# A change to a kernel

A Trainium2 kernel in raw Bass. Each change is traced through the code before it is run; then its result is given, and at the end why.

## The inputs

The reference program's inputs, by name, type and shape:

~~~text
x: float32 [8, 512, 256]
ctx_1024: float32 [8, 64, 256]
mask_Bx1x1xS2_ff0: float32 [8, 1, 1, 64]
L0_xattn_wq: float32 [256, 256]
L0_xattn_bq: float32 [256]
L0_xattn_wk: float32 [256, 256]
L0_xattn_bk: float32 [256]
L0_xattn_wv: float32 [256, 256]
L0_xattn_bv: float32 [256]
L0_xattn_wo: float32 [256, 256]
L0_xattn_bo: float32 [256]
L0_ffn_w_router: float32 [256]
L0_ffn_w_block: float32 [256, 256]
L1_xattn_Wq: float32 [256, 256]
L1_xattn_bq: float32 [256]
L1_xattn_Wk: float32 [256, 256]
L1_xattn_bk: float32 [256]
L1_xattn_Wv: float32 [256, 256]
L1_xattn_bv: float32 [256]
L1_xattn_Wo: float32 [256, 256]
L1_xattn_bo: float32 [256]
L1_ffn_gate_w: float32 [8, 256]
L1_ffn_gate_up_proj: float32 [8, 2048, 256]
L1_ffn_down_proj: float32 [8, 256, 1024]
~~~

## The kernel

This version passes the check below. Parts that the changes do not touch are left out, as marked.

~~~python
from contextlib import ExitStack
import numpy as np
import concourse.bass as bass
from concourse import mybir
P = 128
B, S, D = 8, 512, 256
SK = 64
H, DH = 16, 16
T = B * S
# ... lines 10 to 15 stand in the diff
NG = NPAIR // GP
KEEP = int(S * 0.75)
E, F = 8, 1024
FC = F // P
TOPK = 2
TT = 256
MINT = 2
PAD = TT
CAP = T + MINT * TT
NTMAX = T * TOPK // TT + MINT * E
ROW = D + E + 1
NEG = -1.0e9
EPS = 1e-5
SCALE = float(DH) ** -0.5
# ... lines 30 to 36 stand in the diff
def build(nc, x_in, ctxT_in, maskr_in, maskc_in, w_in, bcol_in, bv_in, bo_in, wb_in, wr_in, gate_in, gu_in, dn_in,
          const_in, sel_in, tok_in, pad_in, zero_in, out):
    f32, f32r, bf16, i32 = mybir.dt.float32, mybir.dt.float32r, mybir.dt.bfloat16, mybir.dt.int32
    ALU, ACT, AX = mybir.AluOpType, mybir.ActivationFunctionType, mybir.AxisListType
    slots = nc.dram_tensor("slots", [E * CAP, ROW], f32).ap()
    ctx = ExitStack()
    ds = bass.ds
    NB2 = 2 * B
# ... lines 45 to 48 left out
    def asf(ap):
        return ap.bitcast(f32)
    with ctx:
        bank = [ctx.enter_context(nc.psum_tensor(f"bank{i}", [P, 512], f32)) for i in range(8)]
        ident = sb("ident", [P, P], f32)
        bounds = sb("bounds", [1, E + 1 + E], i32)
        w_lay, k_lay = [None, None], [None, None]
        with ExitStack() as early:
            w_lay[0] = [sb(f"w0{p}", [P, 4, KD, D], f32r, early) for p in "hl"]
            k_lay[0] = [sb(f"k0{p}", [P, KD, B * SK], f32r, early) for p in "hl"]
        graw = sb("graw", [P, KD, 2 * F], f32)
        draw = sb("draw", [P, FC, D], f32)
        att = ExitStack()
        with att:
            a = lambda name, shape, dt, c=att: sb(name, shape, dt, c)
            x = a("x", [P, T // P, D], f32)
            const = a("const", [P, C_N], f32)
            tokid = a("tokid", [P, T // P], i32)
            sel = a("sel", [P, (NPAIR + 1) * P], f32r)
            mrow = sel[:, NPAIR * P:]
            trib = a("trib", [P, P], bf16)
            oneb = a("oneb", [P, P], bf16)
            epst = a("epst", [P, 1], f32)
            w_lay[1] = [a(f"w1{p}", [P, 4, KD, D], f32r) for p in "hl"]
# ... lines 73 to 79 stand in the diff
            mkc = a("mkc", [P, B], f32)
            mkb = [a(f"mkb{p}", [P, 1], f32) for p in range(2)]
            xn = a("xn", [P, TJ, D], f32)
            x2 = [a(f"x2{p}", [P, TJ, ROW], f32) for p in range(2)]
# ... lines 84 to 90 stand in the diff
            wrh = a("wrh", [P, KD, P], f32r)
            wrl = a("wrl", [P, KD, P], f32r)
            gt = a("gt", [P, KD, E], f32)
            keep = a("keep", [P, 2, TJ], f32)
            sc = a("sc", [P, TJ, 1], f32)
            lg = a("lg", [P, TJ, E], f32)
            m1 = a("m1", [P, TJ], f32)
            rank = a("rank", [P, TJ, E], f32)
            pick = a("pick", [P, TJ, E], f32)
            pickb = a("pickb", [P, TJ, E], bf16)
            es = a("es", [P, TJ, E], f32)
            ex = a("ex", [P, TJ, E], f32)
# ... lines 103 to 109 stand in the diff
            ci = a("ci", [P, 2, E + 1], i32)
            with ExitStack() as raw:
                craw = a("craw", [P, KD * B * 2 * SK], f32, raw)
                wraw = [a(f"wraw{l}", [P, 4, KD, D], f32, raw) for l in range(2)]
                selraw = a("selraw", [P, (NPAIR + 1) * P], f32, raw)
                mraw = a("mraw", [P, B * SK], f32, raw)
# ... lines 116 to 118 left out
            pr = a("pr", [P, NPAIR, S], f32)
            rec = a("rec", [P, 2, TJ, 2 * GP], f32)
            cf = a("cf", [P, TJ, D], f32)
            ch = a("ch", [P, KD, S], f32r)
            cl = a("cl", [P, KD, S], f32r)
            with ExitStack() as routing:
# ... lines 125 to 130 stand in the diff
            cmp2 = a("cmp2", [P, TJ, P], bf16)
            with ExitStack() as cx:
                chi = a("chi", [P, KD * B * 2 * SK], f32r, cx)
# ... lines 134 to 146 stand in the diff
            scattered = [g.scattered0, g.scattered1]
            block = att.enter_context(nc.Block())
            def pipeline(eng, step):
                def loop(n0, layer, side):
                    with eng.Fori(0, 2) as i:
                        for par in range(2):
                            step(i * 2 + (n0 + par), par, layer, layer, layer, side, side)
                step(0, 0, 0, 0, 0, None, None)
                step(1, 1, 0, 0, 0, "ffn", None)
                loop(2, 0, "ffn")
                step(6, 0, 0, 0, 1, "ffn", "ffn")
                step(7, 1, 0, 1, 1, "ffn", "ffn")
                step(8, 0, 1, 1, 1, "ffn", "ffn")
                step(9, 1, 1, 1, 1, "moe", "ffn")
                loop(10, 1, "moe")
                step(14, 0, 1, 1, None, "moe", "moe")
                step(15, 1, 1, None, None, "moe", "moe")
            def tiles(n, layer, j=0, w=TJ):
# ... lines 165 to 170 stand in the diff
                eng.wait_ge(g.bounds_ok, 1)
                with eng.Fori(0, E // 2) as e:
                    r = eng.value_load(bounds[0:1, ds(e * 2 + (E + 1 + half), 1)], min_val=0, max_val=E * CAP - PAD)
                    eng.dma_start(slots[ds(r, PAD), :], pad_in[0:PAD, :]).then_inc(g.pads, 16)
            @block.sync
            def _(sp):
                sp.dma_start(wraw[0][:], w_in[0]).then_inc(g.w0_in, 16)
                sp.dma_start(bcol[:], bcol_in).then_inc(g.w0_in, 16)
                for b in range(2):
                    sp.dma_start(x[:, b * TJ:(b + 1) * TJ, :],
                                 x_in[b * S:(b + 1) * S, :].rearrange("(t p) d -> p t d", p=P)).then_inc(g.x0_in, 16)
                sp.dma_start(wraw[1][:], w_in[1]).then_inc(g.w2_in, 16)
                sp.dma_start(wbraw[:], wb_in).then_inc(g.w1_in, 16)
                sp.dma_start(wrraw[:], wr_in).then_inc(g.w1_in, 16)
                sp.dma_start(bo[:], bo_in).then_inc(g.w1_in, 16)
                sp.dma_start(gt[:], gate_in).then_inc(g.w1_in, 16)
                sp.dma_start(tokid[:], tok_in).then_inc(g.w1_in, 16)
                for b in range(2, B):
                    sp.dma_start(x[:, b * TJ:(b + 1) * TJ, :],
                                 x_in[b * S:(b + 1) * S, :].rearrange("(t p) d -> p t d", p=P)).then_inc(g.x_in, 16)
# ... lines 191 to 204 stand in the diff
            def _(pool):
                pool.memset(mm[:].bitcast(i32), 0)
                pool.memset(mkr[:].bitcast(i32), 0)
                pool.memset(mx[:], 0.0)
                pool.memset(oneb[:], 1.0)
                pool.memset(epst[:], EPS).then_inc(g.pool_ready, 1)
                def keys(n, par, layer):
                    if isinstance(n, int) and n == 0:
                        pool.wait_ge(g.k_lo, 2 * KD)
                        pool.wait_ge(g.v_done, 2 * B)
# ... lines 215 to 228 stand in the diff
                                       v_lay[layer][:, ds(n - layer * B, 1), :, :].rearrange("p o a d -> p (o a) d").unsqueeze(2).to_broadcast([P, NPAIR, 2, DH]),
                                       const[:, C_HALF:C_HALF + 2].unsqueeze(1).unsqueeze(3).to_broadcast([P, NPAIR, 2, DH]),
                                       ALU.mult).then_inc(g.kblk, 1)
                def update(m, par):
                    xb, n2 = x[:, tiles(m, 0), :], x2[par][:, :, 0:D]
                    pool.wait_ge(g.keep_ok, m + 1)
                    pool.wait_ge(g.gelu, m * 2 + 2)
                    pool.tensor_tensor(n2, n2, keep[:, 1, :].unsqueeze(2).to_broadcast([P, TJ, D]), ALU.mult).then_inc(g.x_skip1, 1)
                    pool.tensor_tensor(gl[:], gl[:], keep[:, 0, :].unsqueeze(2).to_broadcast([P, TJ, D]), ALU.mult).then_inc(g.x_skip1, 1)
                    pool.wait_ge(g.x_skip1, m * 2 + 1)
                    pool.sem_inc(g.passed_p, 1)
                    pool.tensor_tensor(xb, xb, n2, ALU.add).then_inc(g.x_skip, 1)
                    pool.wait_ge(g.x_skip, m + 1)
                    pool.sem_inc(g.passed_p, 1)
                    pool.tensor_tensor(xb, xb, gl[:], ALU.add).then_inc(g.ffn_x, 1)
                def add_bo(n, layer):
                    pool.wait_ge(g.xn_ready, n + 1)
                    xb = x[:, tiles(n, layer), :]
                    pool.sem_inc(g.passed_p, 1)
                    pool.tensor_tensor(xb, xb, bo[:, layer, :].unsqueeze(1).to_broadcast([P, TJ, D]), ALU.add).then_inc(g.x_bo, 1)
                def scatter(m, par):
                    pool.wait_ge(g.slot_ok, m - (B - 1))
                    pool.wait_ge(g.xrow_ok, m - (B - 1))
                    pool.sem_inc(g.passed_p, 1)
                    for kk in range(TOPK):
# ... lines 254 to 256 left out
                    pool.wait_ge(scattered[par], (m - (B + par)) * (TOPK * TJ * 8) + TOPK * TJ * 16)
                    pool.sem_inc(g.rows_left, 1)
# ... lines 259 to 264 left out
                def step(n, par, cur, nxt, nn, side, prev):
                    if nxt is not None:
                        keys(n + 1, 1 - par, nxt)
                    if prev == "ffn":
                        update(n - 2, par)
                    if prev == "moe":
                        pool.wait_ge(g.padded, E * 16)
                        scatter(n - 2, par)
                    if nn is not None:
                        add_bo(n + 2, nn)
# ... lines 275 to 278 left out
            def _(act):
                act.preload_act_table_set("natural_log_exp_and_others")
                act.dma_start(craw[:], ctxT_in).then_inc(g.w0_in, 16)
                act.dma_start(const[:], const_in).then_inc(g.const_in, 16)
# ... lines 283 to 287 left out
                def rstd(c, t):
                    act.wait_ge(g.stats, c + 1)
                    act.activation(rs[:, 0, t], mv[:, t, 1], ACT.Ln, bias=epst[:, 0:1]).then_inc(g.ln_act, 1)
                    act.wait_ge(g.ln_act, c + 1)
                    act.activation(rs[:, 1, t], rs[:, 0, t], ACT.Exp, scale=-0.5).then_inc(g.rstd_act, 1)
                def normed(n, c, layer, t0=0):
                    act.wait_ge(g.rstd, c + 1)
                    act.sem_inc(g.passed_a, 1)
                    for j in range(TJ):
                        ins = act.activation(xn[:, j, :], xt(n, layer, j), ACT.Identity, bias=rs[:, 4, t0 + j:t0 + j + 1],
                                             scale=rs[:, 3, t0 + j:t0 + j + 1])
                    ins.then_inc(g.xn_ready, 1)
                def normed2(m, par, side, c, first):
                    act.wait_ge(g.rstd, c + 1)
                    if side == "moe":
# ... lines 303 to 306 left out
                    act.sem_inc(g.passed_a, 1)
                    for j in range(TJ):
                        t = slice(TJ + j, TJ + j + 1)
                        ins = act.activation(x2[par][:, j, 0:D], xt(m, layer_of(side), j), ACT.Identity, bias=rs[:, 4, t], scale=rs[:, 3, t])
# ... lines 311 to 315 left out
                def x2T_hi(m, side):
                    if side == "moe":
                        act.wait_ge(g.ffn_x, B)
                    for c in range(KD):
                        act.wait_ge(g.x2T_ps, m * KD + (c + 1))
                        act.activation(xh[:, c, :] if side == "ffn" else x2T[:, c, :], bank[4 + c][:], ACT.Copy).then_inc(g.x2T_hi, 1)
# ... lines 322 to 328 stand in the diff
                def exps(n, par, layer, pairs):
                    for p in pairs:
                        act.wait_ge(g.st_ps, n * NPAIR + (p + 1))
                        act.activation(pr[:, p, :], bank[4 + p % 2][:], ACT.Exp, scale=SCALE,
                                       bias=mkb[par][:, 0:1] if layer else 0.0).then_inc(g.exp_done, 1)
                def ctx_hi(n):
                    for c in range(KD):
                        act.wait_ge(g.cT_ps, n * KD + (c + 1))
                        act.activation(ch[:, c, :], bank[6 + c][:], ACT.Copy).then_inc(g.ctx_hi, 1)
                def gelu(m, first):
                    if not first:
                        act.wait_ge(g.ffn_x, m)
                    for i, u in enumerate((1, 0)):
# ... lines 342 to 357 left out
                rstd(0, slice(0, 2 * TJ))
                normed(0, 0, 0)
                for layer in range(2):
# ... lines 361 to 366 left out
                    for c in range(KD):
                        act.wait_ge(g.kv_ps, layer * (KD + B) + c + 1)
                        act.activation(k_lay[layer][0][:, c, :], bank[c][:], ACT.Identity,
                                       bias=bcol[:, layer, 1, c:c + 1]).then_inc(g.k_hi, 1)
# ... lines 371 to 374 left out
                act.sem_inc(g.exp_done, 2)
                act.wait_ge(g.mask_ready, 1)
                def step(n, par, cur, nxt, nn, side, prev):
                    exps(n, par, cur, (0, 1))
                    if nxt is not None:
                        xT(n + 1)
                    exps(n, par, cur, (2, 3))
                    rstd(n + 1, slice(0 if nn is not None else TJ, 2 * TJ if side else TJ))
                    if nxt is not None:
                        q_hi(n + 1, 1 - par, nxt)
                    if prev == "moe":
                        ex_(n - 2)
                    exps(n, par, cur, (4, 5))
                    exps(n, par, cur, (6, 7))
                    if side:
                        normed2(n - 1, 1 - par, side, n + 1, prev != side or isinstance(n, int) and n == 2)
                    if nn is not None:
                        normed(n + 2, n + 1, nn)
                    if side:
                        x2T_hi(n - 1, side)
                    ctx_hi(n)
                    if nxt is not None:
                        m_hi(n + 1)
                    if side == "ffn":
                        srow_copy(n - 1)
                        gelu(n - 1, prev is None)
                pipeline(act, step)
                rstd(NB2 + 1, slice(TJ, 2 * TJ))
                ex_(NB2 - 2)
                normed2(NB2 - 1, 1, "moe", NB2 + 1, False)
                x2T_hi(NB2 - 1, "moe")
                ex_(NB2 - 1)
# ... lines 407 to 418 stand in the diff
                def wts(layer, i, cols=slice(None)):
                    return [[w_lay[layer][p][:, i, k, cols] for k in range(KD)] for p in range(2)]
                def transposes(src, b0, done):
                    for c in range(KD):
                        for j in range(TJ):
                            ins = pe.transpose(bank[b0 + c][:, j * P:(j + 1) * P], src[:, j, c * P:(c + 1) * P], ident[:])
# ... lines 425 to 431 left out
                def q_proj(n, layer):
                    pe.wait_ge(g.xT_lo, n * KD + KD)
                    for c in range(KD):
                        wh, wl = wts(layer, 0, slice(c * P, (c + 1) * P))
                        three(bank[c][:], wh, wl, chunks(xh), chunks(xl)).then_inc(g.q_ps, 1)
                def maxima(n, par, layer, units):
# ... lines 438 to 461 stand in the diff
                        pe.matmul(bank[4 + p % 2][:], sel[:, p * P:(p + 1) * P], mm[:], start=False, stop=True).then_inc(g.st_ps, 1)
                def values(n, par, i):
                    pe.wait_ge(g.exp_done, n * NPAIR + (GP * (i + 1) + 2))
                    if i >= 2:
                        pe.wait_ge(g.ctx_f, n * NG + (i - 1))
                    W = 2 * (DH + 1)
# ... lines 468 to 472 left out
                    ins.then_inc(g.pv_ps, 1)
                def ctx_T(n):
                    pe.wait_ge(g.ctx_f, n * NG + NG)
                    transposes(cf, 6, g.cT_ps)
                def out_proj(n, layer):
                    pe.wait_ge(g.ctx_lo, n * KD + KD)
                    wh, wl = wts(layer, 3)
                    for u in range(2):
                        for t in range(2):
                            j = slice((2 * u + t) * P, (2 * u + t + 1) * P)
                            ins = three(bank[u][:, t * D:(t + 1) * D], chunks(ch, j), chunks(cl, j), wh, wl)
                        ins.then_inc(g.o_ps, 1)
                def ffn_mm(m):
                    for u in (1, 0):
                        if u == 0:
                            pe.wait_ge(g.srow, m + 1)
                        for t in range(2):
                            j = slice((2 * u + t) * P, (2 * u + t + 1) * P)
                            ins = three(bank[2 + u][:, t * D:(t + 1) * D], chunks(xh, j), chunks(xl, j), chunks(wbh), chunks(wbl))
                        ins.then_inc(g.f_ps, 1)
                def router(m):
                    pe.wait_ge(g.x2T_lo, m * KD + KD)
                    three(bank[2][:], chunks(wrh), chunks(wrl), chunks(xh), chunks(xl)).then_inc(g.srow_ps, 1)
# ... lines 496 to 524 left out
                for layer in range(2):
# ... lines 526 to 528 left out
                    cview = lambda t: [t[:, k * B * 2 * SK:(k + 1) * B * 2 * SK].rearrange("p (b r s) -> p b r s", r=2, s=SK)[:, :, 0, :] for k in range(KD)]
                    for c in range(KD):
                        wh, wl = wts(layer, 1, slice(c * P, (c + 1) * P))
                        three(bank[c][:], wh, wl, cview(chi), cview(clo)).then_inc(g.kv_ps, 1)
                    wh, wl = wts(layer, 2)
                    for b in range(B):
                        if layer or b >= 4:
                            pe.wait_ge(g.v_done, layer * B + b - 3)
                        dup = lambda t: [t[:, (k * B + b) * 2 * SK:(k * B + b + 1) * 2 * SK] for k in range(KD)]
                        three(bank[4 + b % 4][:, 0:D], dup(chi), dup(clo), wh, wl).then_inc(g.kv_ps, 1)
                pe.wait_ge(g.k_lo, 2 * KD)
                tr(0)
# ... lines 541 to 546 stand in the diff
                def step(n, par, cur, nxt, nn, side, prev):
                    pe.wait_ge(g.q_lo, n * KD + KD)
                    scores(n, par, (0, 1))
                    pe.wait_ge(g.x_new, n * 2 + 1)
                    if nxt is not None:
                        tr(n + 1)
                    scores(n, par, (2, 3))
                    if prev == "ffn":
                        pe.wait_ge(g.score, n - 1)
                    values(n, par, 0)
                    if nxt is not None:
                        q_proj(n + 1, nxt)
                    scores(n, par, (4, 5))
                    values(n, par, 1)
                    if prev == "ffn":
                        count(n - 2)
                    if prev == "moe":
                        positions(n - 2)
                    scores(n, par, (6, 7))
# ... lines 566 to 571 stand in the diff
                            pe.wait_ge(g.slot_read, n - B - 1)
                        maxima(n + 1, 1 - par, nxt, (0, 1))
                    values(n, par, 2)
                    if nxt is not None:
                        maxima(n + 1, 1 - par, nxt, (2, 3))
                    values(n, par, 3)
                    if nxt is not None:
                        maxima(n + 1, 1 - par, nxt, (4, 5))
                    if side:
                        tr2(n - 1, 1 - par)
                    if nxt is not None:
                        maxima(n + 1, 1 - par, nxt, (6, 7))
                    if side == "moe" and nxt is None:
                        gates(n - 1)
                    ctx_T(n)
                    if nxt is not None:
                        maxima_T(n + 1)
                        pe.wait_ge(g.q_lo, (n + 1) * KD + KD)
                    out_proj(n, cur)
                    if side and nxt is not None:
                        pe.wait_ge(g.m_lo, n + 2)
                    if side == "ffn":
# ... lines 594 to 596 left out
                    if side == "moe" and nxt is not None:
                        gates(n - 1)
                pipeline(pe, step)
                positions(NB2 - 2)
                tr2(NB2 - 1, 1)
# ... lines 602 to 605 left out
            def _(v):
                tri8 = const[:, C_TRI8:C_TRI8 + E * E].rearrange("p (e f) -> p e f", f=E)
                NROUTE = 13
                def stats(c, groups):
# ... lines 610 to 614 left out
                    v.sem_inc(g.passed_v, 1)
# ... lines 616 to 619 left out
                def newton(c, t):
                    v.wait_ge(g.rstd_act, c + 1)
                    v.tensor_tensor(rs[:, 2, t], rs[:, 1, t], rs[:, 1, t], ALU.mult).then_inc(g.newton, 1)
                    v.wait_ge(g.newton, c * 4 + 1)
                    v.scalar_tensor_tensor(rs[:, 2, t], mv[:, t, 1], EPS, rs[:, 2, t], ALU.add, ALU.mult).then_inc(g.newton, 1)
                    v.wait_ge(g.newton, c * 4 + 2)
                    v.tensor_scalar(rs[:, 2, t], rs[:, 2, t], -0.5, 1.5, ALU.mult, ALU.add).then_inc(g.newton, 1)
                    v.wait_ge(g.newton, c * 4 + 3)
                    v.tensor_tensor(rs[:, 3, t], rs[:, 1, t], rs[:, 2, t], ALU.mult).then_inc(g.newton, 1)
                    v.wait_ge(g.newton, c * 4 + 4)
                    v.scalar_tensor_tensor(rs[:, 4, t], mv[:, t, 0], -1.0, rs[:, 3, t], ALU.mult, ALU.mult).then_inc(g.rstd, 1)
                def lo(b0, hi, low, src, i, done):
                    for c in range(KD):
                        v.wait_ge(src, i * KD + (c + 1))
                        v.tensor_tensor(low[:, c, :], bank[b0 + c][:], asf(hi[:, c, :]), ALU.subtract).then_inc(done, 1)
# ... lines 635 to 642 stand in the diff
                        v.wait_ge(g.s_ps, n * TJ * KD + (u + 1))
                        v.tensor_reduce(mx[:, j, c * HH:(c + 1) * HH], bank[2 + c][:].rearrange("p (h k) -> p h k", k=SK),
# ... lines 645 to 651 stand in the diff
                                           ALU.mult, ALU.subtract).then_inc(g.m_lo, 1)
                def ctx_f(n, i):
                    v.wait_ge(g.pv_ps, n * NG + (i + 1))
                    o = bank[6 + i % 2][:, 0:TJ * GP * 2 * (DH + 1)].rearrange("p (t h c) -> p t h c", h=2 * GP, c=DH + 1)
                    v.reciprocal(rec[:, i % 2, :, :], o[:, :, :, DH]).then_inc(g.rec_done, 1)
                    v.wait_ge(g.rec_done, n * NG + (i + 1))
                    w = 2 * GP * DH
                    v.tensor_tensor(cf[:, :, i * w:(i + 1) * w].rearrange("p t (h c) -> p t h c", c=DH), o[:, :, :, 0:DH],
                                    rec[:, i % 2, :, :].unsqueeze(3).to_broadcast([P, TJ, 2 * GP, DH]), ALU.mult).then_inc(g.ctx_f, 1)
                def x_up(n, layer):
                    v.wait_ge(g.x_bo, n + 1)
                    for u in range(2):
                        v.wait_ge(g.o_ps, n * 2 + (u + 1))
                        xb = x[:, tiles(n, layer, 2 * u, 2), :]
                        v.tensor_tensor(xb, bank[u][:].rearrange("p (t d) -> p t d", t=2), xb, ALU.add).then_inc(g.x_new, 1)
# ... lines 667 to 669 left out
                def compare(m):
                    v.wait_ge(g.score, m + 1)
                    for j in range(TJ):
                        w = (j + 1) * P
                        v.tensor_scalar(cmp1[:, j, 0:w], srow[:, 0:w], sc[:, j, :], None, ALU.is_lt)
                        if j < TJ - 1:
                            v.tensor_scalar(cmp1[:, j, w:S], srow[:, w:S], sc[:, j, :], None, ALU.is_le)
                        ins = v.scalar_tensor_tensor(cmp2[:, j, :], srow[:, w - P:w], sc[:, j, :],
                                                     const[:, C_TRI:C_TRI + P], ALU.is_equal, ALU.mult)
# ... lines 679 to 686 left out
                def gating(m, par):
# ... lines 688 to 690 left out
                    v.tensor_tensor(es[:], lg[:], m1[:].unsqueeze(2).to_broadcast([P, TJ, E]), ALU.subtract).then_inc(g.lg_sb, 1)
# ... lines 692 to 698 left out
                    v.tensor_scalar(pickb[:], rank[:], float(TOPK), None, ALU.is_lt).then_inc(g.sel_b, 1)
                    dep(v.tensor_scalar(pick[:], rank[:], float(TOPK), None, ALU.is_lt), m, 7)
                def weights(m, par):
# ... lines 702 to 706 left out
                    v.tensor_copy(x2[par][:, :, D + E].bitcast(i32), tokid[:, tiles(m, 1)]).then_inc(g.xrow_ok, 1)
                def slots_of(m, par):
# ... lines 709 to 711 left out
                    v.tensor_tensor(run[:], run[:], bank[3][:, TJ * E:(TJ + 1) * E], ALU.add).then_inc(g.slot_read, 1)
# ... lines 713 to 717 left out
                v.sem_inc(g.x_new, 1)
                v.sem_inc(g.max_done, 2)
                v.sem_inc(g.rows_left, 2)
# ... lines 721 to 723 left out
                v.tensor_tensor(w_lay[0][1][:], wraw[0][:], asf(w_lay[0][0][:]), ALU.subtract).then_inc(g.w_lo, 1)
# ... lines 725 to 731 left out
                v.tensor_copy(run[:], const[:, C_BASE:C_BASE + E]).then_inc(g.v_ready, 1)
                v.wait_ge(g.w_hi, 2)
                v.tensor_tensor(w_lay[1][1][:], wraw[1][:], asf(w_lay[1][0][:]), ALU.subtract).then_inc(g.w_lo, 1)
                for layer in range(2):
                    for c in range(KD):
                        v.wait_ge(g.k_hi, layer * KD + c + 1)
                        v.scalar_tensor_tensor(k_lay[layer][1][:, c, :], bank[c][:], bcol[:, layer, 1, c:c + 1],
                                               asf(k_lay[layer][0][:, c, :]), ALU.add, ALU.subtract).then_inc(g.k_lo, 1)
# ... lines 740 to 752 left out
                v.tensor_scalar(mkc[:], mkc[:], NEG, None, ALU.mult).then_inc(g.setup, 1)
                v.wait_ge(g.setup, 1)
                for r in (0, 32):
                    last = v.tensor_copy(mkr[r:r + 1, :], mraw[r:r + 1, :])
                last.then_inc(g.setup, 1)
                v.wait_ge(g.setup, 2)
                v.tensor_tensor(mkr[32:33, :], mraw[32:33, :], asf(mkr[32:33, :]), ALU.subtract).then_inc(g.mask_ready, 1)
# ... lines 760 to 763 left out
                def step(n, par, cur, nxt, nn, side, prev):
                    if side:
                        v.wait_ge(g.x_new, n * 2 + 1)
                    stats(n + 1, ([(n + 2, nn, 0)] if nn is not None else []) + ([(n - 1, layer_of(side), TJ)] if side else []))
                    if prev == "ffn":
                        score(n - 2)
                    if nxt is not None:
                        lo(0, xh, xl, g.xT_hi, n + 1, g.xT_lo)
                    newton(n + 1, slice(0 if nn is not None else TJ, 2 * TJ if side else TJ))
                    ctx_f(n, 0)
                    if prev == "ffn":
                        compare(n - 2)
                    if prev == "moe":
                        gating(n - 2, par)
                    if nxt is not None:
                        q_lo(n + 1, 1 - par, nxt)
                    ctx_f(n, 1)
                    if prev == "ffn":
                        keeps(n - 2)
                    if prev == "moe":
                        slots_of(n - 2, par)
                        weights(n - 2, par)
                    if nxt is not None:
                        maxes(n + 1, (0, 1))
                    ctx_f(n, 2)
                    if nxt is not None:
                        maxes(n + 1, (2, 3))
                    ctx_f(n, 3)
                    if nxt is not None:
                        maxes(n + 1, (4, 5, 6, 7))
                        maxes_twice(n + 1)
                    if side == "moe" and nxt is None:
                        gating(n - 1, 1 - par)
                    lo(6, ch, cl, g.ctx_hi, n, g.ctx_lo)
                    if nxt is not None:
                        m_lo(n + 1)
                    if side == "ffn":
                        lo(4, xh, xl, g.x2T_hi, n - 1, g.x2T_lo)
                    x_up(n, cur)
                pipeline(v, step)
                v.wait_ge(g.x_new, NB2 * 2 + 1)
# ... lines 805 to 830 left out
        moe(nc, sb, sem, bank, ident, bounds, graw, draw, g.graw_in, scattered, g.pads, slots, gu_in, dn_in, out)
def moe(nc, sb, sem, bank, ident, bounds, graw, draw, graw_in, scattered, pads, slots, gu_in, dn_in, out):
    f32, f32r, i32 = mybir.dt.float32, mybir.dt.float32r, mybir.dt.int32
    ALU, ACT = mybir.AluOpType, mybir.ActivationFunctionType
    ds = bass.ds
# ... lines 836 to 838 left out
    with ExitStack() as m:
# ... lines 840 to 858 left out
        def experts(eng, tile):
            def expert(e, par, more):
                lo = eng.value_load(bounds[0:1, ds(e, 1)], min_val=0, max_val=NTMAX - MINT)
                hi = eng.value_load(bounds[0:1, ds(e + 1, 1)], min_val=MINT, max_val=NTMAX)
# ... lines 863 to 871 left out
        def _(sp):
            for s in scattered:
                sp.wait_ge(s, B // 2 * TOPK * TJ * 16)
            sp.wait_ge(pads, E * 16)
            def tile(t, e, lo, par, more):
                sp.wait_ge(g.x_read, t + 1)
                row = nc.s_assert_within(e * CAP + (t - lo) * TT, 0, E * CAP - TT,
                                         skip_runtime_bounds_check_because="an expert has at most CAP / TT tiles")
                sp.dma_start(xs[:], slots[ds(row, TT), :].rearrange("(s p) r -> p s r", p=P)).then_inc(g.x_in, 16)
            experts(sp, tile)
            last = sp.value_load(bounds[0:1, E:E + 1], min_val=MINT, max_val=NTMAX)
            sp.wait_ge(g.x_read, last + 1)
            sp.dma_start(xs[:], slots[0:TT, :].rearrange("(s p) r -> p s r", p=P)).then_inc(g.x_in, 16)
        @block.gpsimd
        def _(pool):
            pool.sem_inc(g.y_free, 1)
            last = pool.value_load(bounds[0:1, E:E + 1], min_val=MINT, max_val=NTMAX)
            with pool.Fori(0, last) as t:
                pool.wait_ge(g.y_ok, t + 2)
                pool.sem_inc(g.passed, 1)
                for s in range(SJ):
                    pool.indirect_dma_start(out, bass.IndirectOffsetOnAxis(ap=tk[:, s, :], axis=0),
                                            y[:, s, :], None, compute_op=ALU.add).then_inc(g.added, 16)
                pool.wait_ge(g.added, t * (SJ * 16) + SJ * 16)
                pool.sem_inc(g.y_free, 1)
        @block.scalar
        def _(act):
            def piece(c, par):
                act.activation(inner(gw[par][0], c), inner(graw, c), ACT.Copy)
                act.activation(dw[par][0][:, c, :], draw[:, c, :], ACT.Copy).then_inc(g.w_hi, 1)
            def load(e):
                act.dma_start(graw[:], gu_in[ds(e, 1)].rearrange("o p k f -> p (o k) f")).then_inc(g.w_in, 16)
                act.dma_start(draw[:], dn_in[ds(e, 1)].rearrange("o p k f -> p (o k) f")).then_inc(g.w_in, 16)
# ... lines 905 to 930 left out
            act.wait_ge(graw_in, 32)
# ... lines 932 to 934 left out
            act.dma_start(graw[:], gu_in[1]).then_inc(g.w_in, 16)
            act.dma_start(draw[:], dn_in[1]).then_inc(g.w_in, 16)
# ... lines 937 to 977 left out
        def _(v):
            v.sem_inc(g.x_read, 1)
            v.sem_inc(g.y_ok, 1)
            v.sem_inc(g.h_f, NB)
            def piece(n, c, par):
                v.wait_ge(g.w_hi, n + (c + 1))
                v.tensor_tensor(inner(gw[par][1], c), inner(graw, c), inner(gw[par][0], c).bitcast(f32), ALU.subtract)
                v.tensor_tensor(dw[par][1][:, c, :], draw[:, c, :], dw[par][0][:, c, :].bitcast(f32), ALU.subtract).then_inc(g.w_lo, 1)
            def xT(t):
                v.wait_ge(g.xT_hi, t + 1)
                v.tensor_tensor(xl[:], bank[0][:], xh[:].bitcast(f32), ALU.subtract).then_inc(g.xT_lo, 1)
                v.tensor_copy(meta[0][:], xs[:, :, D:ROW]).then_inc(g.x_read, 1)
            def h_f(t, f):
                v.wait_ge(g.silu, t * FC + (f + 1))
                v.tensor_tensor(hf[f % 4][:], bank[2 + f % NB][:, TT:2 * TT], sg[f % 2][:], ALU.mult).then_inc(g.h_f, 1)
            def h_lo(t, f):
                v.wait_ge(g.h_hi, t * FC + (f + 1))
                v.tensor_tensor(hl[:, f, :], hf[f % 4][:], hh[:, f, :].bitcast(f32), ALU.subtract).then_inc(g.h_lo, 1)
            def tile(t, e, lo, par, more):
# ... lines 997 to 1012 left out
                v.tensor_copy(wt[:], meta[1][:, :, ds(e, 1)]).then_inc(g.wt_ok, 1)
                v.wait_ge(g.wt_ok, t + 1)
                v.wait_ge(g.y_ps, t + 1)
                for s in range(SJ):
                    ins = v.tensor_scalar(y[:, s, :], bank[6][:, s * D:(s + 1) * D], wt[:, s, :], None, ALU.mult)
                ins.then_inc(g.y_ok, 1)
            for c in range(FC):
                piece(0, c, 0)
            xT(0)
            experts(v, tile)
def _constants():
    c = np.zeros((P, C_N), np.float32)
# ... lines 1025 to 1031 stand in the diff
        if r % 32 < H:
            n, h = (r % 32) // 2, (r % 32) % 2
            sel[r, n, h * SK:(h + 1) * SK] = 1
    sel[0, NPAIR] = sel[32, NPAIR] = 1
    e = np.arange(E + 1)
    c[:, C_TRI8:C_TRI8 + (E + 1) * E] = (np.arange(E)[None, :] < e[:, None]).reshape(1, -1)
    c[:, C_BASE:C_BASE + E] = np.arange(E) * CAP
    tok = (np.arange(T // P)[None, :] * P + p[:, None]).astype(np.int32)
    pad = np.zeros((MINT * TT, ROW), np.float32)
    pad[:, ROW - 1] = (T + np.arange(MINT * TT)).astype(np.int32).view(np.float32)
    return c, sel.reshape(P, -1), tok, pad, np.zeros((MINT * TT, D), np.float32)
def kernel(**inputs):
    import concourse.bacc as bacc
    from concourse.bass_utils import run_bass_kernel_spmd
    i = {k: np.asarray(v) for k, v in inputs.items()}
    def rows(w):
        return np.ascontiguousarray(w.reshape(-1, P, w.shape[-1]).transpose(1, 0, 2))
    w = [[rows(i[f"L0_xattn_w{n}"].T) for n in "qkvo"], [rows(i[f"L1_xattn_W{n}"]) for n in "qkvo"]]
    bias = lambda n: np.stack([i[f"L{l}_xattn_b{n}"] for l in range(2)])
    bcol = np.stack([bias("q"), bias("k")], 1).reshape(2, 2, KD, P).transpose(3, 0, 1, 2)
    every = lambda v: np.broadcast_to(v[None], (P,) + v.shape)
    ctxT = rows(i["ctx_1024"].reshape(B * SK, D).T).reshape(P, KD, B, 1, SK).repeat(2, axis=3).reshape(P, -1)
    mask = i["mask_Bx1x1xS2_ff0"].reshape(B, SK)
    router = rows(np.broadcast_to(i["L0_ffn_w_router"][:, None], (D, P)))
    gu = i["L1_ffn_gate_up_proj"].transpose(0, 2, 1).reshape(E, KD, P, 2 * F).transpose(0, 2, 1, 3)
    dn = i["L1_ffn_down_proj"].transpose(0, 2, 1).reshape(E, FC, P, D).transpose(0, 2, 1, 3)
    const, sel, tok, pad, zero = _constants()
    arrays = dict(
        x_in=i["x"].reshape(T, D), ctxT_in=ctxT, maskr_in=mask.reshape(1, B * SK), maskc_in=np.concatenate([mask.T, mask.T]),
        w_in=np.stack([np.stack(l, 1) for l in w]), bcol_in=bcol, bv_in=every(bias("v")), bo_in=every(bias("o")),
        wb_in=rows(i["L0_ffn_w_block"]), wr_in=router, gate_in=rows(i["L1_ffn_gate_w"].T),
        gu_in=gu, dn_in=dn, const_in=const, sel_in=sel, tok_in=tok, pad_in=pad, zero_in=zero)
# ... lines 1064 to 1070 left out
~~~

## The check

Each version is built for the chip and then run in the instruction-level simulator with its race detector on. The run must end, and the outputs must be finite and agree with the reference within bounds. A version can fail by a data race, a semaphore race, a deadlock, NaN or inf, wrong values, a read of memory that it has not written, or a refusal by the build. The simulator fills memory that was never written with NaN and refuses most reads of bytes that still belong to an earlier tile. The race detector takes semaphore waits and drains, with what follows from them, as order. Queue order serves between TensorE's matmuls and transposes, except in the row-tile case below; on another engine it does not order a compute instruction's write after an earlier compute instruction's read, whatever the distance. It also counts as data races, when nothing orders them, two engines on one PSUM bank and 32-partition quadrant, reads included; two matmuls from different row tiles of one tiling mode into one bank and quadrant; and two Pool instructions in which different Q7 cores both read or both write the same 16 partitions, the cores being counted from each operand's start partition. A wait on an engine's compute instruction covers its earlier compute instructions. Most reads of SBUF or PSUM bytes last written under another tensor's name are refused, padding included.

## Change 1, to the kernel above

~~~diff
--- before.py
+++ after.py
@@ -10,6 +10,7 @@
 TJ = S // P
 KD = D // P
 HH = H // KD
+QH = HH // 2
 NPAIR = H // 2
 PH = NPAIR // 2
 GP = 2
@@ -30,7 +31,7 @@
 C_ID = 0
 C_TRI = C_ID + P
 C_BD = C_TRI + P
-C_HALF = C_BD + HH
+C_HALF = C_BD + QH
 C_TRI8 = C_HALF + 2
 C_BASE = C_TRI8 + (E + 1) * E
 C_N = C_BASE + E
@@ -73,7 +74,8 @@
             k_lay[1] = [a(f"k1{p}", [P, KD, B * SK], f32r) for p in "hl"]
             v_lay = [a(f"v{l}", [P, B, NPAIR, DH], f32) for l in range(2)]
             bcol = a("bcol", [P, 2, 2, KD], f32)
-            kb = [a(f"kb{p}", [P, 2, KD, HH * SK], f32r) for p in range(2)]
+            kt = a("kt", [P, 2, KD, QH * SK], f32r)
+            kb = [a(f"kb{p}", [P, 2, KD, 2, QH * SK], f32r) for p in range(2)]
             vb = [a(f"vb{p}", [P, NPAIR, 2, DH + 1], f32) for p in range(2)]
             mkr = a("mkr", [P, B * SK], f32r)
             bo = a("bo", [P, 2, D], f32)
@@ -84,7 +86,7 @@
             st = a("st", [P, 2 * TJ, 6], f32)
             mv = a("mv", [P, 2 * TJ, 2], f32)
             rs = a("rs", [P, 5, 2 * TJ], f32)
-            mx = a("mx", [P, TJ, P], f32)
+            mx = a("mx", [P, TJ + 1, P // 2], f32)
             mm = a("mm", [P, S], f32r)
             wbh = a("wbh", [P, KD, D], f32r)
             wbl = a("wbl", [P, KD, D], f32r)
@@ -103,7 +105,6 @@
             sm = a("sm", [P, 2, TJ], f32)
             run = a("run", [P, E], f32)
             slot = a("slot", [P, TJ, E], f32)
-            s2 = a("s2", [P, TOPK, TJ, E], f32)
             sf = a("sf", [P, TOPK, TJ], f32)
             si = [a(f"si{p}", [P, TOPK, TJ], i32) for p in range(2)]
             cn = a("cn", [P, 4, E + 1], f32)
@@ -125,6 +126,7 @@
                 x2T = a("x2T", [P, KD, S], f32, routing)
                 r1 = a("r1", [P, TJ, E, E], f32, routing)
                 r2 = a("r2", [P, TJ, E, E], f32, routing)
+                s2 = a("s2", [P, TOPK, TJ, E], f32, routing)
             gl = a("gl", [P, TJ, D], f32)
             srow = a("srow", [P, S], f32)
             cmp1 = a("cmp1", [P, TJ, S], bf16)
@@ -134,13 +136,12 @@
                 clo = a("clo", [P, KD * B * 2 * SK], f32r, cx)
             xh = a("xh", [P, KD, S], f32r)
             xl = a("xl", [P, KD, S], f32r)
-            qh = [a(f"qh{p}", [P, KD, S], f32r) for p in range(2)]
-            ql = [a(f"ql{p}", [P, KD, S], f32r) for p in range(2)]
+            qq = [a(f"qq{p}", [P, KD, 2, S], f32r) for p in range(2)]
             g = type("Sems", (), {k: sem(k) for k in (
                 "x0_in x_in const_in w0_in w1_in w2_in pool_ready setup v_ready mask_ready c_hi w_hi "
                 "w_lo kv_ps k_hi k_lo v_done bn stats ln_act rstd_act newton rstd xn_ready x2_ready "
                 "xT_ps xT_hi xT_lo x2T_ps x2T_hi x2T_lo q_ps q_hi q_lo s_ps max_done max_twice mT_ps m_hi m_lo "
-                "st_ps exp_done pv_ps rec_done ctx_f cT_ps ctx_hi ctx_lo o_ps x_bo x_new kblk passed_v passed_a "
+                "st_ps exp_done pv_ps rec_done ctx_f cT_ps ctx_hi ctx_lo o_ps x_bo x_new kb_in kblk passed_v passed_a "
                 "passed_p ones f_ps gelu srow_ps srow sc_ps score cmp cnt_ps keep_ok x_skip1 x_skip ffn_x lg_ps lg_sb exps "
                 "sel_b pos_ps slot_read slot_ok xrow_ok rows_left scattered0 scattered1 x_out bounds_ok route counts "
                 "wb_hi graw_in padded pads").split()})
@@ -165,6 +166,8 @@
                 return ds(n * TJ + (j - layer * B * TJ), w)
             def xt(n, layer, j):
                 return x[:, tiles(n, layer, j, 1), :].rearrange("p o d -> p (o d)")
+            LO, HI = slice(0, P // 2), slice(P // 2, P)
+            QUARTERS = ((LO, 0, LO, HI), (HI, 1, HI, LO))
             def layer_of(side):
                 return 0 if side == "ffn" else 1
             def pad_slots(eng, half):
@@ -191,14 +194,27 @@
                 sp.dma_start(out[T:T + MINT * TT, :], zero_in).then_inc(g.x_out, 16)
                 with sp.Fori(0, E) as e:
                     sp.dma_start(slots[ds(e * CAP + PAD, (MINT - 1) * TT), :], pad_in[PAD:MINT * TT, :]).then_inc(g.padded, 16)
-                sp.wait_ge(g.o_ps, 2 * B)
-                sp.wait_ge(g.kblk, B)
-                sp.dma_start(graw[:], gu_in[0]).then_inc(g.graw_in, 16)
-                sp.dma_start(draw[:], dn_in[0]).then_inc(g.graw_in, 16)
-                with sp.Fori(0, B) as b:
-                    sp.wait_ge(g.x_new, (b + B) * 2 + 3)
-                    sp.dma_start(out[ds(b * S, S), :].rearrange("(t p) d -> p t d", p=P),
-                                 x[:, ds(b * TJ, TJ), :]).then_inc(g.x_out, 16)
+                def keys_in(n, par):
+                    sp.wait_ge(g.kblk, n + 1)
+                    for q, src in enumerate((LO, HI)):
+                        for dst in (LO, HI):
+                            sp.dma_start(asf(kb[par][dst, :, :, q, :]), asf(kt[src, :, :, :])).then_inc(g.kb_in, 16)
+                def x_to_out(n):
+                    sp.wait_ge(g.x_new, n * 2 + 3)
+                    sp.dma_start(out[ds(n * S - B * S, S), :].rearrange("(t p) d -> p t d", p=P),
+                                 x[:, tiles(n, 1), :]).then_inc(g.x_out, 16)
+                keys_in(0, 0)
+                def step(n, par, cur, nxt, nn, side, prev):
+                    if nxt is not None:
+                        keys_in(n + 1, 1 - par)
+                    if side == "moe":
+                        x_to_out(n - 1)
+                    if side == "moe" and prev == "ffn":
+                        sp.wait_ge(g.o_ps, 2 * B)
+                        sp.dma_start(graw[:], gu_in[0]).then_inc(g.graw_in, 16)
+                        sp.dma_start(draw[:], dn_in[0]).then_inc(g.graw_in, 16)
+                pipeline(sp, step)
+                x_to_out(NB2 - 1)
                 pad_slots(sp, 0)
                 sp.wait_ge(g.x_out, (B + 1) * 16)
             @block.gpsimd
@@ -215,14 +231,16 @@
                         pool.wait_ge(g.const_in, 96)
                     else:
                         pool.wait_ge(g.mT_ps, n)
+                        pool.wait_ge(g.kb_in, n * 64)
+                        pool.sem_inc(g.passed_p, 1)
                     if isinstance(n, int) and n < 2:
                         pool.tensor_copy(vb[par][:, :, :, DH:DH + 1], const[:, C_HALF:C_HALF + 2].unsqueeze(1).unsqueeze(3).to_broadcast([P, NPAIR, 2, 1]))
                     for part in range(2):
                         for c in range(KD):
                             pool.tensor_tensor(
-                                kb[par][:, part, c, :].rearrange("p (h k) -> p h k", h=HH),
-                                asf(k_lay[layer][part][:, c, ds(n * SK - layer * B * SK, SK)]).unsqueeze(1).to_broadcast([P, HH, SK]),
-                                const[:, C_BD:C_BD + HH].unsqueeze(2).to_broadcast([P, HH, SK]), ALU.mult)
+                                kt[:, part, c, :].rearrange("p (h k) -> p h k", h=QH),
+                                asf(k_lay[layer][part][:, c, ds(n * SK - layer * B * SK, SK)]).unsqueeze(1).to_broadcast([P, QH, SK]),
+                                const[:, C_BD:C_BD + QH].unsqueeze(2).to_broadcast([P, QH, SK]), ALU.mult)
                     if layer:
                         pool.tensor_copy(mkb[par][:], mkc[:, ds(n - B, 1)])
                     pool.tensor_tensor(vb[par][:, :, :, 0:DH],
@@ -322,7 +340,9 @@
                 def q_hi(n, par, layer):
                     for c in range(KD):
                         act.wait_ge(g.q_ps, n * KD + (c + 1))
-                        act.activation(qh[par][:, c, :], bank[c][:], ACT.Identity, bias=bcol[:, layer, 0, c:c + 1]).then_inc(g.q_hi, 1)
+                        for rows, q, hi, lo in QUARTERS:
+                            ins = act.activation(qq[par][hi, c, q, :], bank[c][rows, :], ACT.Identity, bias=bcol[rows, layer, 0, c:c + 1])
+                        ins.then_inc(g.q_hi, 1)
                 def m_hi(n):
                     act.wait_ge(g.mT_ps, n + 1)
                     act.activation(mm[0:64, :], bank[2][0:64, :], ACT.Copy, scale=-1.0).then_inc(g.m_hi, 1)
@@ -407,12 +427,12 @@
                 pad_slots(act, 1)
             @block.tensor
             def _(pe):
-                def three(o, ahi, alo, bhi, blo, last=True):
+                def three(o, ahi, alo, bhi, blo):
                     n = len(ahi)
                     for c in range(n):
                         pe.matmul(o, ahi[c], bhi[c], start=c == 0, stop=False)
                         pe.matmul(o, ahi[c], blo[c], start=False, stop=False)
-                        ins = pe.matmul(o, alo[c], bhi[c], start=False, stop=last and c == n - 1)
+                        ins = pe.matmul(o, alo[c], bhi[c], start=False, stop=c == n - 1)
                     return ins
                 def chunks(t, *rest):
                     return [t[(slice(None), k) + rest] for k in range(KD)]
@@ -438,24 +458,24 @@
                     for u in units:
                         j, c = u // KD, u % KD
                         pe.wait_ge(g.max_done, n * TJ * KD + (u + 1))
-                        ins = pe.matmul(bank[2 + c][:], qh[par][:, c, j * P:(j + 1) * P], kb[par][:, 0, c, :],
-                                        start=True, stop=not layer)
                         if layer:
-                            ins = pe.matmul(bank[2 + c][:], mrow, mkr[:, ds(n * SK - B * SK, SK)].unsqueeze(1).to_broadcast([P, HH, SK]),
-                                            start=False, stop=True)
+                            pe.matmul(bank[2 + c][:], mrow, mkr[:, ds(n * SK - B * SK, SK)].unsqueeze(1).to_broadcast([P, HH, SK]),
+                                      start=True, stop=False)
+                        for q in range(2):
+                            ins = pe.matmul(bank[2 + c][:, q * QH * SK:(q + 1) * QH * SK], qq[par][:, c, q, j * P:(j + 1) * P],
+                                            kb[par][:, 0, c, q, :], start=not layer, stop=not layer or q == 1)
                         ins.then_inc(g.s_ps, 1)
                 def maxima_T(n):
                     pe.wait_ge(g.max_twice, n + 1)
                     for j in range(TJ):
-                        ins = pe.transpose(bank[2][:, j * P:(j + 1) * P], mx[:, j, :], ident[:])
+                        ins = pe.transpose(bank[2][:, j * P:(j + 1) * P], mx[:, j:j + 2, :].rearrange("p a b -> p (a b)"), ident[:])
                     ins.then_inc(g.mT_ps, 1)
                 def scores(n, par, pairs):
                     for p in pairs:
-                        c, o = p // PH, (p % PH) * P
+                        c, q, o = p // PH, p % PH // 2, p % 2 * P
                         pe.wait_ge(g.exp_done, n * NPAIR + (p + 1))
-                        k_ = kb[par]
-                        three(bank[4 + p % 2][:], [k_[:, 0, c, o:o + P]], [k_[:, 1, c, o:o + P]],
-                              [qh[par][:, c, :]], [ql[par][:, c, :]], last=False)
+                        for part in range(2):
+                            pe.matmul(bank[4 + p % 2][:], kb[par][:, part, c, q, o:o + P], qq[par][:, c, q, :], start=part == 0, stop=False)
                     if pairs[0] == 0:
                         pe.wait_ge(g.m_lo, n + 1)
                     for p in pairs:
@@ -541,6 +561,7 @@
                 q_proj(0, 0)
                 pe.wait_ge(g.q_hi, KD)
                 pe.wait_ge(g.kblk, 1)
+                pe.wait_ge(g.kb_in, 64)
                 maxima(0, 0, 0, range(TJ * KD))
                 maxima_T(0)
                 pe.wait_ge(g.v_done, 2 * B)
@@ -566,6 +587,7 @@
                     if nxt is not None:
                         pe.wait_ge(g.q_hi, (n + 1) * KD + KD)
                         pe.wait_ge(g.kblk, n + 2)
+                        pe.wait_ge(g.kb_in, n * 64 + 128)
                         if prev == "ffn":
                             pe.wait_ge(g.keep_ok, n - 1)
                         if prev == "moe":
@@ -635,8 +657,10 @@
                 def q_lo(n, par, layer):
                     for c in range(KD):
                         v.wait_ge(g.q_hi, n * KD + (c + 1))
-                        v.scalar_tensor_tensor(ql[par][:, c, :], bank[c][:], bcol[:, layer, 0, c:c + 1], asf(qh[par][:, c, :]),
-                                               ALU.add, ALU.subtract).then_inc(g.q_lo, 1)
+                        for rows, q, hi, lo in QUARTERS:
+                            ins = v.scalar_tensor_tensor(qq[par][lo, c, q, :], bank[c][rows, :], bcol[rows, layer, 0, c:c + 1],
+                                                         asf(qq[par][hi, c, q, :]), ALU.add, ALU.subtract)
+                        ins.then_inc(g.q_lo, 1)
                 def maxes(n, units):
                     for u in units:
                         j, c = u // KD, u % KD
@@ -645,7 +669,7 @@
                                         AX.X, ALU.max).then_inc(g.max_done, 1)
                 def maxes_twice(n):
                     v.wait_ge(g.max_done, n * TJ * KD + (TJ * KD + 2))
-                    v.tensor_copy(mx[:, :, 32:32 + H], mx[:, :, 0:H]).then_inc(g.max_twice, 1)
+                    v.tensor_copy(mx[:, 0:TJ, 32:32 + H], mx[:, 0:TJ, 0:H]).then_inc(g.max_twice, 1)
                 def m_lo(n):
                     v.wait_ge(g.m_hi, n + 1)
                     v.scalar_tensor_tensor(mm[32:64, :], bank[2][32:64, :], -1.0, asf(mm[32:64, :]),
@@ -1025,7 +1049,7 @@
     p = np.arange(P)
     c[:, C_ID:C_ID + P] = np.eye(P)
     c[:, C_TRI:C_TRI + P] = p[:, None] < p[None, :]
-    c[:, C_BD:C_BD + HH] = (p[:, None] // DH) == np.arange(HH)[None, :]
+    c[:, C_BD:C_BD + QH] = (p[:, None] // DH) % QH == np.arange(QH)[None, :]
     c[:, C_HALF:C_HALF + 2] = (p[:, None] // SK) == np.arange(2)[None, :]
     sel = np.zeros((P, NPAIR + 1, P), np.float32)
     for r in range(2 * 32):
~~~

### Trace

1. The hunks in order:
 - QH = HH // 2 = 4 is new, and the C_BD block of the constants shrinks from 8 to 4 columns.
 - kt [P,2,2,256] is new. kb becomes [P,2,2,2,256] for each parity.
 - mx becomes [P,5,64].
 - s2 moves into the `routing` stack.
 - qh and ql merge into qq[par] [P,2,2,512]. Semaphore kb_in is added.
 - LO, HI and QUARTERS are added.
 - SP gets keys_in (four SBUF copies, kb_in += 64 a batch) and x_to_out, and joins `pipeline`.
 - Pool writes kt in place of kb and waits on kb_in.
 - q_hi (ACT) and q_lo (DVE) write quarters of qq.
 - `three` loses `last`.
 - maxima, maxima_T and scores (PE) read the new layouts; banks 2 to 5.
 - PE gets two kb_in waits.
 - maxes_twice is limited to 0:TJ. The C_BD constant is taken modulo QH.

2. Arithmetic. H = 16, KD = 2, HH = 8. Chunk c holds heads on partitions in groups of 16, with heads 0-3 in LO and 4-7 in HI. kt row p fills block (p // 16) % 4. keys_in copies kt[LO] to both halves of kb q=0, and kt[HI] to both halves of q=1. qq q=0 holds hi at LO and lo at HI; q=1 holds hi at HI and lo at LO. The product over 128 partitions is therefore k_part·(q_hi + q_lo), and part 0 plus part 1 gives the full product. In scores, p = 2 gives c=0, q=1, o=0 (heads 4, 5) and p = 7 gives c=1, q=1, o=128 (heads 6, 7 of the chunk). The values come out right.

3. PSUM flags in maxima. Layer 0: both q matmuls start with `start=True` on the same bank, at columns 0:256 and then 256:512. The Trainium skill's PSUM page says that such a flag clears the bits of the bank and not its data. Nothing accumulates afterwards, so the first half stays. Layer 1: the mask matmul starts over all 512 columns, and both quarters then add. This closes.

4. Space. kt adds 4096 B, mx loses 768, s2 leaves 256 to the overlay and const loses 16: about +3 KiB per partition. kb and qq keep their totals (16384 B each). Other allocations are left out, so no total can be formed.

5. Operands. q_lo reads bank[c][rows] (PSUM), bcol[rows] and qq[hi] (SBUF). In both QUARTERS `hi` equals `rows`, so the SBUF inputs start on the same partition. Only the output is shifted by 64. mx[:, j:j+2, :] flattens to 128 contiguous columns; at j=3 it takes row 4, which `pool.memset(mx[:], 0.0)` wrote. Rows 64:128 of the transpose are not used by `mm[0:64, :]`. No illegal operand is seen.

6. kb_in as a semaphore. Could two batches in flight fill one wait? keys(n) on Pool waits `g.kb_in, n * 64` before it rewrites kt, and SP waits `g.kblk, n + 1` before it issues batch n. Batch n therefore starts only after all 64·n have arrived, and every wait is at a full batch. PE waits 64 for n=0, and `n * 64 + 128` for n+1, which is 128 at n=0 and 1024 at n=14. That closes.

7. Overwriting kb[par] by DMA. Keys n overwrite what scores(n-2) read. Pool waits `g.mT_ps, n`, set by maxima_T(n-1), which PE issues after scores(n-2). SP inherits this through kblk. Closed.

8. SP's program. At n=9, side "moe" and prev "ffn": keys_in(10), then x_to_out(8) waits x_new 19 = 1 + 2·9, reached by x_up(8) in step 8. Then o_ps 16 is out_proj(7). kblk 11 already covers the removed kblk wait of 8. At n=15, nxt is None, so x_to_out(14) and finally x_to_out(15) at x_new 33. No cycle.

9. s2 in the overlay. Its bytes follow r2 and fall on cmp1's. It is used by moe work only, from step 10; `keeps(7)` precedes that on DVE in step 9. The lines of slots_of that use s2 are left out; no fault is visible.

10. qq and its readers. Before, maxima read only qh, so its wait on q_hi was enough. Now `qq[par][:, c, q, j * P:(j + 1) * P]` takes all 128 partitions, and half of them are written by DVE's q_lo. Which wait orders that read? For tile 0 PE runs:
 `q_proj(0, 0)`, `wait_ge(g.q_hi, KD)`, `wait_ge(g.kblk, 1)`, `wait_ge(g.kb_in, 64)`, `maxima(0, ...)`.
 None is q_lo. Inside maxima, u=0 waits max_done ≥ 1 and u=1 waits ≥ 2, both met by `v.sem_inc(g.max_done, 2)`. The place where DVE calls q_lo(0) is left out, so tile 1, whose call in `step` is printed, is to be traced.

11. Tile 1, in step 0 (par 0, nxt 0, prev None). The PE waits before maxima(1, 1, 0, (0, 1)) are, beside the `xn_ready` wait of `tr`, which ACT's `normed` gives:
 - q_lo ≥ 2, which is tile 0's.
 - x_new 1, an initial increment.
 - xT_lo 4, which DVE gives in `lo(0, xh, xl, ...)`, before q_lo(1).
 - exp_done for scores and values: ACT's instructions.
 - q_hi 4, ACT.
 - kblk 2 and kb_in 128: Pool and SP.
 - max_done 9 and 10: the initial 2 plus 8 from maxes(0) make 10, so both pass before maxes(1).
 The ctx_f waits in values exist only for i ≥ 2, after this maxima call; the keep_ok and slot_read waits need prev.

12. Could one of those carry q_lo(1) indirectly? DVE's step 0 order is stats(1), lo(0), newton(1), ctx_f(0,0), q_lo(1), ctx_f(0,1). ACT before exps(6,7) waits stats (`rstd(1)`) and q_ps, both before q_lo(1). normed comes after the exps and waits for newton's rstd, also earlier. Pool's keys(1) waits mT_ps 1 and kb_in 64, neither from q_lo(1). SP waits kblk. So nothing leads from q_lo(1) to PE's first two units of maxima(1).

13. Consequence. DVE writes `qq[1][lo, c, q, :]` and PE reads the same bytes with no order between them. From step 2 on, prev is "ffn", and keep_ok n-1 comes from keeps(n-2), which follows q_lo(n+1) on DVE; later slot_read does the same. Only the early tiles are open. For timing, tile 1's kb_in needs five Pool multiplications and four copies, with about 2 µs of fixed cost per DMA in the Trainium skill's DMA page, so q_lo may well land first and the values be right. The race detector counts waits, not luck.

14. Correction to the scope of step 10: scores is sound, since it follows `wait_ge(g.q_lo, n * KD + KD)` in step and only maxima lacks the wait. Stale or unwritten lo halves are possible if q_lo is late, but the missing order holds on every schedule. The forecast is a data race between q_lo on DVE and the maxima matmuls on PE over qq, met in step 0 at the latest. Layout, flags, kb_in counts and SP's order all closed.

Verdict before the run: it fails with a data race (chance of passing: 5 in 100).

### Result

The version failed with a data race.

~~~text
RaceCondition: Single-core race (core 0)
READ(qq0) without proper synchronization with prior op WRITE(qq0) which is DVE instruction #66, but this READ is only synchronized with DVE instructions through #65.
Prior Instruction I-5238 : DVE TensorScalarPtr wait:S[q_hi]>=1 out=[dt.float32r@qq0_set+131072:[[2048, 64], [1, 512]]] in=[dt.float32@bank0_set:[[512, 64], [1, 512]], dt.float32@bcol_set:[[8, 64], [1, 1]], dt.float32@qq0_set:[[2048, 64], [1, 512]]] op0=AluOpType.add reverse0=False op1=AluOpType.subtract reverse1=False apply_transpose=False is_tensor_scalar_addr=False is_scalar_tensor_tensor=True is_tensor_tensor_scan=False negate_second_output=False 
Current Instruction I-2230 :  PE Matmult wait:S[max_done]>=1 out=[dt.float32@bank2_set:[[512, 128], [1, 256]]] in=[dt.float32r@kb0_set:[[2048, 128], [1, 256]], dt.float32r@qq0_set:[[2048, 128], [1, 128]]] start_tensor_calc=True stop_tensor_calc=True tile_size=(128, 128) tile_position=(0, 0) 
~~~

## Trying a fix

Steps 10 to 12 found this. DVE #66 is the first `q_lo` quarter of tile 0, into partitions 64 on of `qq0`; the matmul of `maxima` (`max_done` >= 1) is ordered only through #65. The `q_hi` waits before both `maxima` calls must become `q_lo` waits, at the start and in `step`.

~~~diff
--- before.py
+++ after.py
@@ -560,5 +560,5 @@
                 tr(0)
                 q_proj(0, 0)
-                pe.wait_ge(g.q_hi, KD)
+                pe.wait_ge(g.q_lo, KD)
                 pe.wait_ge(g.kblk, 1)
                 pe.wait_ge(g.kb_in, 64)
@@ -586,5 +586,5 @@
                     scores(n, par, (6, 7))
                     if nxt is not None:
-                        pe.wait_ge(g.q_hi, (n + 1) * KD + KD)
+                        pe.wait_ge(g.q_lo, (n + 1) * KD + KD)
                         pe.wait_ge(g.kblk, n + 2)
                         pe.wait_ge(g.kb_in, n * 64 + 128)
~~~

`q_lo` itself waits on `q_hi`, so its count covers both halves of `qq`. In `step` DVE reaches `q_lo(n + 1)` after `ctx_f(n, 0)`, whose values PE has already issued, so no cycle arises. For tile 0 the call is left out; #66 following what PE has already waited for makes it likely that it precedes `maxes(0)`. The main risk is a second fault, in the copies or in `s2`, hidden so far. Chance of passing: 82 in 100.

The patched version passed the check.

The run confirms that the two waits suffice in the simulator, where the passing run also rules out a deadlock at tile 0. The forecast had guessed from left-out lines that `q_lo(0)` precedes `maxes(0)`. The patched version was not run on a chip. It cures the fault and gives up an overlap of `maxima` with `q_lo` in the early tiles. No run tested the hunk in `step` alone.

## Why change 1 failed

The rule that decides the case is that an engine which reads what another engine wrote needs a wait that reaches that write. It stands in the Trainium skill's big-picture page, which calls unsynced access to one memory a real hazard. Before the change `maxima` read `qh` and not `ql`, and only ACT wrote `qh`, so for the queries the `q_hi` wait was enough. A chip could read a stale or unwritten low half, though timing may often hide it (not run).

The trace in hindsight. The forecast was right. Step 10 decided it: it asked which wait orders the read of the half that `q_lo` writes, and found none printed for tile 0. With the place of `q_lo(0)` left out, it moved to tile 1, while the message names tile 0. The list in step 11 leaves out the `m_lo` wait in `scores`, which serves tile 0 and changes nothing. Steps 4 and 9 rested partly on left-out lines. The patched version keeps the kt copies, the `kb_in` counts, the start flags, the s2 overlay and SP's order, so those doubts pass the simulator's check. The race of tile 1 in steps 11 and 12 follows from the code; no run reported it.

To carry over. When two tiles filled by different engines are merged into one and a reader is widened to the whole, check that the reader's waits reach the writes of each engine, directly or through other waits, for the first tile as well as in the loop.
